# A change to a kernel

A Trainium2 kernel in raw Bass. Each change is traced through the code before it is run; then its result is given, and at the end why.

## The inputs

From the reference program:

~~~python
kernel_name = 'mk_sandwich_d1_jaxref_r4_9cf318'
~~~

The reference program's inputs, by name, type and shape:

~~~text
L0_attn_x: float32 [4, 1024, 256]
L0_attn_ln_w: float32 [256]
L0_attn_ln_b: float32 [256]
L0_attn_uv_w: float32 [1152, 256]
L0_attn_uv_b: float32 [1152]
L0_attn_gamma: float32 [2, 128]
L0_attn_beta: float32 [2, 128]
L0_attn_w: float32 [255]
L0_attn_o_w: float32 [256, 512]
L0_attn_o_b: float32 [256]
L0_ffn_ln_g: float32 [256]
L0_ffn_ln_b: float32 [256]
L0_ffn_attn_w: float32 [256, 256]
L0_ffn_attn_b: float32 [256]
L0_ffn_gate_w: float32 [256, 8]
L0_ffn_w1: float32 [8, 256, 1024]
L0_ffn_b1: float32 [8, 1024]
L0_ffn_w2: float32 [8, 1024, 256]
L0_ffn_b2: float32 [8, 256]
L0_ffn_next_w: float32 [256, 256]
L0_ffn_next_b: float32 [256]
~~~

## The kernel

This version passes the check below. Parts that the changes do not touch are left out, as marked.

~~~python
import concourse.bass as bass
from concourse import mybir
from contextlib import ExitStack
import numpy as np
f32 = mybir.dt.float32
f32r = mybir.dt.float32r
ACT = mybir.ActivationFunctionType
ALU = mybir.AluOpType
P = 128
B, T, H = 4, 1024, 256
KH = H // P
E = 512
KE = E // P
S = 128
# ... lines 15 to 17 left out
TT = T // P
# ... lines 19 to 30 left out
def is_first(n):
    return isinstance(n, int) and n == 0
# ... lines 33 to 36 left out
def wait_apart(eng, passed, *waits):
    for _, value in waits:
        eng.compute_val(value)
    eng.wait_ge(*passed)
    for sem, value in waits:
        eng.wait_ge(sem, value)
def program(nc, x, uvw, ow, w, cols, vbias, obias, cos, sin, w1, w2, aw, nw, b1, b2, nbias, out):
    bias_rows = nc.dram_tensor("bias_rows", [P, EXT], f32, kind="Internal").ap()
    x2 = nc.dram_tensor("x2_dram", [B * T, H], f32, kind="Internal").ap()
    ratios = nc.dram_tensor("ratios", [HALF], f32, kind="Internal").ap()
    ctx = ExitStack()
    with ctx:
# ... lines 49 to 133 left out
        def attn_bank(e, d):
            return M[d] if is_first(e) else M[KH + d]
        def before(e, f):
            return 0 if is_first(e) and f == 0 else KF * e + f - 1
# ... lines 138 to 147 left out
        def first_done(name):
            return first_order.index(name) + 1
# ... lines 150 to 187 left out
        x0_loaded = sem("x0_loaded")
# ... lines 189 to 197 left out
        x1_ready = sem("x1_ready")
# ... lines 199 to 217 left out
        q_ready = sem("q_ready")
        k_ready = sem("k_ready")
        v_biased = sem("v_biased")
        v_staged = sem("v_staged")
        v_ready = sem("v_ready")
# ... lines 223 to 265 left out
        ratio_ready = sem("ratio_ready")
        ratio_stored = sem("ratio_stored")
        ratio_loaded = sem("ratio_loaded")
        l5_ready = sem("l5_ready")
        etr_done = sem("etr_done")
        x4T_ready = sem("x4T_ready")
# ... lines 272 to 293 left out
        def _(sp):
            uvw_v = uvw.rearrange("(k p) n -> p k n", p=P)
            sp.dma_start(xin[:, 0:2, :], xh_v[0, 0, :, 0:2, :]).then_inc(x0_loaded, 16)
            sp.dma_start(xin[:, 2:TH, :], xh_v[0, 0, :, 2:TH, :]).then_inc(x2_loaded, 16)
            sp.dma_start(uvw_raw[:, :, 2 * E:], uvw_v[:, :, 2 * E:]).then_inc(uvw_b_loaded, 16)
            sp.dma_start(xin[:, TH:, :], xh_v[0, 1]).then_inc(xin_loaded, 16)
            sp.dma_start(uvw_raw[:, :, 0:E], uvw_v[:, :, 0:E]).then_inc(uvw_u_loaded, 16)
            sp.dma_start(cosT[:, :], cos).then_inc(rope_loaded, 16)
            sp.dma_start(sinT[:, :], sin).then_inc(rope_loaded, 16)
            sp.wait_ge(row_built, 4)
            sp.dma_start(bias_rows, row).then_inc(row_stored, 16)
            sp.dma_start(ob_row[:, :], obias.partition_broadcast(P)).then_inc(ob_loaded, 16)
            sp.wait_ge(row_stored, 16)
            sp.dma_start(bias[:, SKEW0:SKEW1],
                         bass.AP(tensor=bias_rows.tensor, offset=P - 1, ap=[[EXT - 1, P], [1, SKEW1 - SKEW0]])
                         ).then_inc(bias_loaded, 16)
            sp.dma_start(ow_raw, ow.rearrange("(k p) n -> p k n", p=P)).then_inc(ow_loaded, 16)
            sp.dma_start(b1c[:, :], b1).then_inc(b_loaded, 16)
            sp.dma_start(b2c[:, :], b2).then_inc(b_loaded, 16)
            sp.wait_ge(v_ready, TT)
            def half(b, h, ahead):
                sp.wait_ge(x2_stored, 32 * b + 16 * h)
                sp.dma_start(xres[:, :, :], xh_v[b, h]).then_inc(xres_loaded, 16)
                if ahead:
                    sp.wait_ge(x1_ready, TT * (b + 1))
                    sp.dma_start(xin[:, :, :], x_v[b + 1]).then_inc(xin_loaded, 16)
                sp.wait_ge(x2_ready, 2 * b + h + 1)
                sp.dma_start(x2_v[b, h], xres[:, :, :]).then_inc(x2_stored, 16)
            half(0, 0, True)
            half(0, 1, False)
            with sp.Fori(1, B - 1) as b:
                half(b, 0, True)
                half(b, 1, False)
            def load_x(e):
                sp.wait_ge(l5_ready, e)
                for m in range(2):
                    sp.dma_start(xf[:, 2 * m:2 * m + 2, :], xe_v[m, e]).then_inc(xf_loaded, 16)
            def store_ratio(e):
                sp.wait_ge(ratio_ready, e + 1)
                with nc.allow_non_contiguous_dma(reason="512 floats, one for each token"):
                    sp.dma_start(ratios_v, ratio[:, :, 0]).then_inc(ratio_stored, 16)
            def load_ratio(e):
                wait_apart(sp, (x0_loaded, 16), (ratio_stored, 16 * (e + 1)), (x4T_ready, 2 * e))
                sp.dma_start(ratio_row[:, :], ratios.partition_broadcast(P)).then_inc(ratio_loaded, 16)
            def load_w1(e):
                sp.wait_ge(w1_ready, NQ * e)
                sp.dma_start(w1_raw[:, :, :], w1_v[e]).then_inc(w1_loaded, 16)
            def load_w2(e):
                sp.wait_ge(w2_ready, NQ * e)
                sp.dma_start(w2_raw[:, :, :], w2_v[e]).then_inc(w2_loaded, 16)
            def load_residual(e):
                sp.wait_ge(out_stored, 32 * e)
                for m in range(2):
                    sp.dma_start(xr[:, 2 * m:2 * m + 2, :], xe_v[m, e]).then_inc(xr_loaded, 16)
            def store(e):
                sp.wait_ge(out_ready, e + 1)
                for m in range(2):
                    sp.dma_start(out_v[m, e], xr[:, 2 * m:2 * m + 2, :]).then_inc(out_stored, 16)
            def load_half(h):
                sp.wait_ge(x2_stored, 32 * (B - 1) + 16 * h)
                sp.dma_start(xres[:, :, :], xh_v[B - 1, h]).then_inc(xres_loaded, 16)
            def store_half(h):
# ... lines 356 to 369 stand in the diff
            store_ratio(0)
            load_ratio(0)
# ... lines 372 to 390 stand in the diff
            store(0)
            load_residual(1)
            load_ratio(3)
            with sp.Fori(2, NX - 2) as e:
                load_x(e + 2)
                load_w1(e + 1)
                load_w2(e + 1)
                store_ratio(e + 2)
                store(e - 1)
                load_residual(e)
                load_ratio(e + 2)
            load_w1(NX - 1)
            load_w2(NX - 1)
            store(NX - 3)
            load_residual(NX - 2)
            store(NX - 2)
            load_residual(NX - 1)
            for t in range(TH):
                sp.wait_ge(out_ready, NX + t)
                sp.dma_start(out_v[t // 2, NX - 1, :, t % 2, :], xr[:, t, :]).then_inc(out_stored, 16)
            sp.wait_ge(out_stored, 32 * (NX - 1) + 16 * TH)
        @block.gpsimd
        def _(pool):
            nc.gpsimd.memset(ident[:, :], 0.0).then_inc(ident_steps, 1)
            nc.gpsimd.memset(eps[:, :, :], EPS)
            nc.gpsimd.memset(zero[:, :, :], 0.0)
            nc.gpsimd.memset(mhalf[:, :, :], -0.5).then_inc(mhalf_set, 1)
            pool.wait_ge(ident_steps, 1)
            nc.gpsimd.affine_select(out=ident[:, :], in_=ident[:, :], compare_op=ALU.not_equal, fill=1.0,
                                    base=0, pattern=[[-1, P]], channel_multiplier=1).then_inc(ident_steps, 1)
            pool.wait_ge(mhalf_set, 1)
            def normalise(c, h):
                pool.wait_ge(stats_ready, 2 * c + h - 1)
                pool.wait_ge(x1_ready, TT * c)
# ... lines 425 to 467 left out
            def shortcut(b):
                if is_first(b):
                    pool.wait_ge(ob_loaded, 16)
                for t in range(TT):
                    pool.wait_ge(x1_ready, TT * b + t + 1)
# ... lines 473 to 478 left out
            def rope_k_affine(c, h):
                wait_apart(pool, (rope_loaded, 32),
                           (base_ready, 2 * c + h + 1),
                           (k_ready, 2 * c + h))
# ... lines 483 to 495 left out
            def k_low(c, h):
                cs = slice(h * HALF, (h + 1) * HALF)
                pool.wait_ge(k_hi_ready, 2 * c + h + 1)
                nc.gpsimd.tensor_tensor(k_lo[:, cs], tk[:, :], k_hi[:, cs].bitcast(f32), ALU.subtract
                                        ).then_inc(k_ready, 1)
# ... lines 501 to 532 left out
                rates(c - 1, 1)
                k_low(c, 1)
                finish(c - 1, 1)
            def stage2(b, ahead):
                shortcut(b)
                if ahead:
                    for h in range(NH):
                        normalise(b + 1, h)
                        normalise_once(b + 1, h)
                else:
                    factors(0)
                    factors(1)
                rates(b, 0)
                if ahead:
                    finish(b, 0)
            def factors(e):
                pool.wait_ge(xstats_ready, e + 1)
                pool.wait_ge(l5_ready, e)
                pool.wait_ge(ratio_stored, 16 * e)
                n = 7 * e
                var = xmv[:, :, 1:2]
                nc.gpsimd.tensor_tensor(e1[:, :, :], var, eps[:, 0:TH, :], ALU.add).then_inc(eln_steps, 1)
                nc.gpsimd.tensor_tensor(e5[:, :, :], zero[:, 0:TH, :], xmv[:, :, 0:1], ALU.subtract
                                        ).then_inc(eln_steps, 1)
                pool.wait_ge(eln_steps, n + 2)
                nc.gpsimd.tensor_tensor(e3[:, :, :], e1[:, :, :], eps[:, 0:TH, :], ALU.mult).then_inc(eln_steps, 1)
                pool.wait_ge(eln_steps, n + 3)
                nc.gpsimd.tensor_tensor(e3[:, :, :], e3[:, :, :], var, ALU.add).then_inc(eln_steps, 1)
                pool.wait_ge(eln_steps, n + 4)
                nc.gpsimd.tensor_tensor(e4[:, :, :], e3[:, :, :], mhalf[:, 0:TH, :], ALU.pow).then_inc(eln_steps, 1)
                nc.gpsimd.tensor_tensor(e2[:, :, :], e1[:, :, :], mhalf[:, 0:TH, :], ALU.pow).then_inc(eln_steps, 1)
                pool.wait_ge(eln_steps, n + 6)
                nc.gpsimd.tensor_tensor(e6[:, :, :], e5[:, :, :], e4[:, :, :], ALU.mult).then_inc(e4_ready, 1)
# ... lines 566 to 577 stand in the diff
            def w2_low(e, q):
                ks = slice(q * WQ2, (q + 1) * WQ2)
                pool.wait_ge(w2_hi_ready, NQ * e + q + 1)
                nc.gpsimd.tensor_tensor(w2_lo[:, ks, :], w2_raw[:, ks, :], w2_hi[:, ks, :].bitcast(f32),
                                        ALU.subtract).then_inc(w2_ready, 1)
            def expert(e, first, last, ahead):
                if first:
                    w2_low(e, 0)
                    w2_low(e, 1)
                    finish(B - 1, 0)
                w2_low(e, 2)
# ... lines 589 to 599 stand in the diff
                    w2_low(e + 1, 1)
            first_rate(0)
            first_rate(1)
            pool.wait_ge(uvw_v_hi, 1)
            nc.gpsimd.tensor_tensor(uvw_lo[:, 1, E:2 * E], uvw_raw[:, 1, E:2 * E], uvw_hi[:, 1, E:2 * E].bitcast(f32),
                                    ALU.subtract).then_inc(uvw_v_split, 1)
            bias_row()
            first_rate(2)
            pool.wait_ge(uvw_u_hi, 1)
            nc.gpsimd.tensor_tensor(uvw_lo[:, :, 0:E], uvw_raw[:, :, 0:E], uvw_hi[:, :, 0:E].bitcast(f32),
                                    ALU.subtract).then_inc(uvw_u_split, 1)
            first_shortcut_rates()
            pool.wait_ge(rope_loaded, 32)
            pool.wait_ge(col_loaded, 16)
            pool.wait_ge(first_ready, 6)
            first_stage1()
            stage2(0, True)
            stage1(1)
            with pool.Fori(1, B - 1) as b:
                stage2(b, True)
                stage1(b + 1)
            stage2(B - 1, False)
            expert(0, True, False, True)
            expert(1, False, False, True)
            with pool.Fori(2, NX - 2) as e:
                expert(e, False, False, True)
            expert(NX - 2, False, False, False)
            expert(NX - 1, False, True, False)
            for t in range(TH):
                pool.wait_ge(gstats_ready, NX + t)
                nc.gpsimd.tensor_tensor(g1[:, t, :], gmv[:, t, 1:2], eps[:, t, :], ALU.add).then_inc(gfin_steps, 1)
                pool.wait_ge(gfin_steps, NX + t)
                nc.gpsimd.tensor_tensor(g2[:, t, :], g1[:, t, :], mhalf[:, t, :], ALU.pow).then_inc(g2_ready, 1)
        @block.scalar
        def _(act):
# ... lines 635 to 639 left out
            def xn(c, m):
                h, k = m // KH, m % KH
                act.wait_ge(tr_done, 4 * c + m + 1)
                if m < 2:
                    act.wait_ge(v_ready, TT * c)
# ... lines 645 to 699 left out
            def kn_high(b, n):
                act.wait_ge(kn_staged, 16 * b + n + 1)
                if n >= KR:
                    act.wait_ge(kv_done, 16 * b + n - KR + 1)
                nc.scalar.activation(kn_hi[:, n % KR, :], kt[:, n % 2, :], ACT.Copy).then_inc(kn_hi_ready, 1)
# ... lines 705 to 718 left out
            def u_tile(c, i):
                h, e = i // KE, i % KE
                act.wait_ge(uv_done, 18 * c + 2 + 2 * i + 2)
                act.wait_ge(acc_read, 8 * c)
                bank = W[(3 + 2 * i) % 4] if i < TT - 1 else A[3]
                nc.scalar.activation(u[:, e, h * HALF:(h + 1) * HALF], bank[:, :], ACT.Silu,
                                     bias=col[:, C_UVB + e:C_UVB + e + 1]).then_inc(u_ready, 1)
# ... lines 726 to 728 left out
                nc.scalar.activation(dst[:, h * HALF:(h + 1) * HALF], src[:, :], ACT.Copy).then_inc(ready, 1)
            def first_stage1():
                act.wait_ge(uvw_u_split, 1)
                act.wait_ge(uvw_b_split, 1)
                act.wait_ge(uvw_v_split, 2)
                first_v_tile(0)
                first_v_tile(1)
                first_v_tile(2)
                first_xn(2)
                first_base_half(0)
                first_u_tile(0)
                first_u_tile(1)
                first_v_tile(3)
                high(0, 0, q_staged, tq, q_hi, q_hi_ready)
                first_u_tile(2)
                first_u_tile(3)
                first_v_tile(4)
                high(0, 0, k_staged, tk, k_hi, k_hi_ready)
                first_v_tile(5)
                first_base_half(1)
                first_u_tile(4)
                first_u_tile(5)
                kn_high(0, 0)
                first_v_tile(6)
                first_u_tile(6)
                first_u_tile(7)
                first_v_tile(7)
            def stage1(c):
                for e in range(KE - 1):
                    o_high(c - 1, 1, e)
                base_half(c, 0)
                o_high(c - 1, 1, KE - 1)
# ... lines 761 to 772 stand in the diff
                    if i == 3:
                        high(c, 1, q_staged, tq, q_hi, q_hi_ready)
                    if i == 5:
                        anorm(c - 1, 1)
                        high(c, 1, k_staged, tk, k_hi, k_hi_ready)
            def shortcut(b, t):
                if t == 0:
                    act.wait_ge(r1_ready, 2 * b + 2)
                    act.wait_ge(x2_ready, 2 * b)
                nc.scalar.activation(x1o[:, t, :], xin[:, t, :], ACT.Identity, bias=nmr[:, t, :],
                                     scale=r1[:, t, :]).then_inc(x1_ready, 1)
            def stage2(b, ahead):
                for n in range(16):
                    if n:
                        kn_high(b, n)
                    if n == 1 and is_first(b):
                        high(0, 1, k_staged, tk, k_hi, k_hi_ready)
                    if n in (1, 2):
                        for t in range(TH):
                            shortcut(b, (n - 1) * TH + t)
                    if n == 3 and is_first(b):
                        act.wait_ge(ow_loaded, 16)
                        nc.scalar.activation(ow_hi[:, :, :], ow_raw, ACT.Copy).then_inc(ow_hi_ready, 1)
                    if n == 4 and is_first(b):
                        high(0, 1, q_staged, tq, q_hi, q_hi_ready)
                    if n == 9:
                        for e in range(KE):
                            o_high(b, 0, e)
                    if n == 15 and ahead:
                        anorm(b, 0)
                    if not ahead:
                        if n == 4:
                            nc.scalar.activation(warm[:, :], zero[:, 0, :], ACT.Gelu)
                            act.wait_ge(aw_loaded, 16)
                            nc.scalar.activation(aw_hi[:, :, :], aw_raw[:, :, :], ACT.Copy).then_inc(small_hi, 1)
                        if 5 <= n < 5 + NQ:
                            w1_high(0, n - 5)
                        if n == 7:
                            inner(0)
                        if n == 12:
                            turned(0, 0)
                            turned(0, 1)
                    if not ahead:
                        continue
                    if n == 8:
                        hat(b + 1, 0)
                    if n == 9:
                        xn(b + 1, 0)
                        xn(b + 1, 1)
                    if n == 10:
                        hat(b + 1, 1)
                    if n == 14:
                        xn(b + 1, 2)
                        xn(b + 1, 3)
# ... lines 827 to 832 stand in the diff
                last.then_inc(l5_ready, 1)
            def turned(e, k):
                act.wait_ge(etr_done, 2 * e + k + 1)
                act.wait_ge(attn_done, 2 * e)
                act.wait_ge(l5T_ready, 2 * e)
                if is_first(e):
                    act.wait_ge(v_ready, TT * B)
                    act.wait_ge(q_ready, 2 * B)
                    act.wait_ge(k_ready, 2 * B)
                gain, shift = col[:, C_FG + k:C_FG + k + 1], col[:, C_FB + k:C_FB + k + 1]
                nc.scalar.activation(l5_hi[:, k, :], turn_bank(e, k)[:, :], ACT.Identity, bias=shift, scale=gain)
                nc.scalar.activation(l5T[:, k, :], turn_bank(e, k)[:, :], ACT.Identity, bias=shift, scale=gain
                                     ).then_inc(l5_staged, 1)
            def xa_high(e, d):
                act.wait_ge(xa_staged, 2 * e + d + 1)
                act.wait_ge(up_done, KF * e)
                nc.scalar.activation(xa_hi[:, d, :], xa[:, d, :], ACT.Copy).then_inc(xa_hi_ready, 1)
            def hidden(e, f):
                act.wait_ge(up_done, KF * e + f + 1)
                if f >= HR or not (is_first(e)):
                    act.wait_ge(down_done, KF * e + f - HR + 1)
                act.wait_ge(h_ready, before(e, f))
                b = b1c[:, bass.ds(e * KF + f, 1)]
                nc.scalar.activation(h_hi[:, f % HR, :], HB[f % 2][:, :], ACT.Gelu, bias=b)
                nc.scalar.activation(h32[:, f % 2, :], HB[f % 2][:, :], ACT.Gelu, bias=b).then_inc(h_staged, 1)
            def y_high(e, d):
                act.wait_ge(next_done, 2 * e)
                act.wait_ge(y_ready, 2 * e)
                if d == 0:
                    act.wait_ge(y_done, e + 1)
                else:
                    act.wait_ge(down_done, KF * (e + 1))
# ... lines 865 to 879 left out
            def expert(e, first, last, ahead):
                for f in range(KF):
                    hidden(e, f)
                    if f == 0 and first:
                        o_high(B - 1, 1, KE - 1)
                    if f == 0 and not first:
                        w2_high(e, 1)
                    if f == 1 and first:
# ... lines 888 to 890 left out
                    if f == 1:
                        if not first:
                            w1_high(e, 2)
                        w2_high(e, 2)
                    if f == 2:
                        if not first:
# ... lines 897 to 900 left out
                    if f == 3 and first:
                        act.wait_ge(nw_loaded, 16)
                        nc.scalar.activation(nw_hi[:, :, :], nw_raw[:, :, :], ACT.Copy).then_inc(small_hi, 1)
                    if f == 3 and not first:
# ... lines 905 to 955 left out
        def _(dve):
            def stats(c, h):
# ... lines 958 to 961 left out
                wait_apart(dve, (x0_loaded, 16), (stats_raw, 2 * c + h - 1))
# ... lines 963 to 993 left out
            def first_v_bias(i):
                dve.wait_ge(uv_done, first_done(f"v{i}"))
                if i >= 4:
                    dve.wait_ge(v_ready, i - 3)
                nc.vector.tensor_tensor(spare[i % 4], first_bank[f"v{i}"][:, :], vb_row[:, :], ALU.add
                                        ).then_inc(v_biased, 1)
            def first_v_low(i):
                dve.wait_ge(v_staged, i + 1)
                nc.vector.tensor_tensor(v_lo[:, i, :], spare[i % 4], v_hi[:, i, :].bitcast(f32),
                                        ALU.subtract).then_inc(v_ready, 1)
# ... lines 1004 to 1023 left out
            def residual(b, h, r):
                j = 2 * h + r
                dve.wait_ge(proj_done, 4 * b + j + 1)
                if j == 0:
                    dve.wait_ge(x1o_ready, b + 1)
                pair = x1o[:, 2 * j:2 * j + 2, :].rearrange("p t d -> p (t d)")
                nc.vector.tensor_tensor(pair, W[2 + r][:, :], pair, ALU.add).then_inc(a_ready, 1)
            def astats(b, h):
                dve.wait_ge(a_ready, 4 * b + 2 * h + 2)
                for t in range(TH):
                    last = nc.vector.bn_stats(araw6[:, t, :], x1o[:, h * TH + t, :])
                last.then_inc(astats_raw, 1)
                dve.wait_ge(x2_ready, 2 * b + h)
                wait_apart(dve, (x0_loaded, 16), (astats_raw, 2 * b + h + 1))
                for t in range(TH):
                    last = nc.vector.bn_aggr(amv[:, t, :], araw6[:, t, :])
                last.then_inc(astats_ready, 1)
# ... lines 1041 to 1047 left out
            def rope_q(c, h):
                dve.wait_ge(base_ready, 2 * c + h + 1)
                dve.wait_ge(q_ready, 2 * c + h)
# ... lines 1051 to 1067 left out
            def v_bias(c, i):
                dve.wait_ge(uv_done, 18 * c + 2 + 2 * i + 1)
                dve.wait_ge(xn_ready, 4 * c)
                dve.wait_ge(v_ready, TT * c + max(i - 1, 0))
# ... lines 1072 to 1074 left out
            def v_low(c, i):
                dve.wait_ge(v_staged, TT * c + i + 1)
                nc.vector.tensor_tensor(v_lo[:, i, :], stage[:, i % 2, :], v_hi[:, i, :].bitcast(f32),
                                        ALU.subtract).then_inc(v_ready, 1)
# ... lines 1079 to 1093 left out
            def first_stage1():
# ... lines 1095 to 1098 left out
                                        uvw_hi[:, :, 2 * E:].bitcast(f32), ALU.subtract).then_inc(uvw_b_split, 1)
                first_v_bias(1)
                first_v_bias(2)
                first_v_low(0)
                first_v_bias(3)
                first_v_low(1)
                first_v_low(2)
                first_xn_low(2)
                dve.wait_ge(rope_loaded, 32)
                rope_q(0, 0)
                first_v_low(3)
                rope_q_sum(0, 0)
                first_v_bias(4)
                low(0, 0, q_hi_ready, tq, q_hi, q_lo, q_ready)
                first_v_bias(5)
                first_v_low(4)
                first_v_bias(6)
                first_v_low(5)
                first_v_bias(7)
                dve.wait_ge(bias_loaded, 16)
                dve.wait_ge(flat_built, 2)
                scaled(0, 0)
                squared(0, 0)
                scaled(0, 1)
                kn_low(0, 0)
            def stage1(c):
                gate(c - 1, 1)
                gate_low(c - 1, 1)
                v_bias(c, 0)
                rope_q(c, 0)
                v_bias(c, 1)
                rope_q_sum(c, 0)
# ... lines 1131 to 1139 stand in the diff
                astats(c - 1, 1)
                rope_q_sum(c, 1)
                v_bias(c, 4)
                v_low(c, 3)
                low(c, 1, q_hi_ready, tq, q_hi, q_lo, q_ready)
                v_bias(c, 5)
                v_low(c, 4)
                v_bias(c, 6)
                v_low(c, 5)
                scaled(c, 0)
                squared(c, 0)
                v_bias(c, 7)
                kn_low(c, 0)
                scaled(c, 1)
            def stage2(b, ahead):
                for n in range(16):
                    if n:
                        squared(b, n)
                        if n == 9:
                            gate(b, 0)
# ... lines 1160 to 1170 stand in the diff
                        rope_q_sum(0, 1)
                    if n == 4 and is_first(b):
                        dve.wait_ge(ow_hi_ready, 1)
                        nc.vector.tensor_tensor(ow_lo[:, :, :], ow_raw, ow_hi[:, :, :].bitcast(f32),
                                                ALU.subtract).then_inc(ow_split, 1)
                        low(0, 1, q_hi_ready, tq, q_hi, q_lo, q_ready)
                    if n == 9:
                        gate_low(b, 0)
                    if n == (11 if ahead else 10):
                        residual(b, 0, 0)
                        residual(b, 0, 1)
                    if not ahead:
                        if n == 10:
                            dve.wait_ge(small_hi, 1)
                            nc.vector.tensor_tensor(aw_lo[:, :, :], aw_raw[:, :, :], aw_hi[:, :, :].bitcast(f32),
# ... lines 1186 to 1205 stand in the diff
                    if n == 5:
                        dve.wait_ge(xin_loaded, 16 * (b + 2))
                        stats(b + 1, 0)
                    if n == 6:
                        stats(b + 1, 1)
                    if n == 10:
                        xn_low(b + 1, 0)
                        xn_low(b + 1, 1)
                if ahead:
                    xn_low(b + 1, 2)
                    xn_low(b + 1, 3)
            def xstats(e):
                dve.wait_ge(eln_steps, 7 * e)
                dve.wait_ge(l5_ready, e)
                dve.wait_ge(xf_loaded, 32 * (e + 1))
                for t in range(TH):
                    last = nc.vector.bn_stats(xraw6[:, t, :], xf[:, t, :])
                last.then_inc(xstats_raw, 1)
                wait_apart(dve, (xf_loaded, 32), (xstats_raw, e + 1))
                for t in range(TH):
                    last = nc.vector.bn_aggr(xmv[:, t, :], xraw6[:, t, :])
                last.then_inc(xstats_ready, 1)
            def gnorm(e):
                dve.wait_ge(g2_ready, e + 1)
                for t in range(TH):
                    last = nc.vector.tensor_scalar(g[:, t, :], g[:, t, :], gmv[:, t, 0:1], g2[:, t, :],
                                                   ALU.subtract, ALU.mult)
                last.then_inc(gn_ready, 1)
            def l5_low(e, k):
                dve.wait_ge(l5_staged, 2 * e + k + 1)
                nc.vector.tensor_tensor(l5_lo[:, k, :], l5T[:, k, :], l5_hi[:, k, :].bitcast(f32),
                                        ALU.subtract).then_inc(l5T_ready, 1)
            def x4_turned(e, k):
                dve.wait_ge(l5_staged, 2 * e + k + 1)
                dve.wait_ge(ratio_loaded, 16 * (e + 1))
# ... lines 1241 to 1251 left out
                                            ALU.subtract).then_inc(xa_ready, 1)
            def h_low(e, f):
                dve.wait_ge(h_staged, KF * e + f + 1)
                nc.vector.tensor_tensor(h_lo[:, f % HR, :], h32[:, f % 2, :], h_hi[:, f % HR, :].bitcast(f32),
                                        ALU.subtract).then_inc(h_ready, 1)
            def y_low(e, d):
                dve.wait_ge(y_staged, 2 * e + d + 1)
                nc.vector.scalar_tensor_tensor(y_lo[:, d, :], Y[d][:, :], b2c[:, bass.ds(e * KH + d, 1)],
                                               y_hi[:, d, :].bitcast(f32), ALU.add, ALU.subtract
                                               ).then_inc(y_ready, 1)
            def next_bias(e, r):
                dve.wait_ge(next_done, 2 * e + r + 1)
                nc.vector.tensor_tensor(g[:, 2 * r:2 * r + 2, :].rearrange("p t d -> p (t d)"), M[2 + r][:, :],
                                        nb_row[:, :, :].rearrange("p t d -> p (t d)"), ALU.add
                                        ).then_inc(g_biased, 1)
            def gstats(e):
                dve.wait_ge(g_ready, 2 * e + 2)
                for t in range(TH):
                    last = nc.vector.bn_stats(graw6[:, t, :], g[:, t, :])
                last.then_inc(gstats_raw, 1)
                wait_apart(dve, (xf_loaded, 32), (gstats_raw, e + 1))
                for t in range(TH):
                    last = nc.vector.bn_aggr(gmv[:, t, :], graw6[:, t, :])
                last.then_inc(gstats_ready, 1)
            def w1_low(e, q):
                ns = slice(q * WQ1, (q + 1) * WQ1)
                dve.wait_ge(w1_hi_ready, NQ * e + q + 1)
                nc.vector.tensor_tensor(w1_lo[:, :, ns], w1_raw[:, :, ns], w1_hi[:, :, ns].bitcast(f32),
                                        ALU.subtract).then_inc(w1_ready, 1)
            def expert(e, first, last, ahead):
                for f in range(KF):
                    if f == KF - 1 and not last:
# ... lines 1284 to 1289 stand in the diff
                    if f == 2 and first:
                        residual(B - 1, 1, 0)
                        residual(B - 1, 1, 1)
                        astats(B - 1, 1)
                    if f == 2 and not first:
                        w1_low(e, 3)
                        dve.wait_ge(out_ready, e - 1)
                        next_bias(e - 1, 0)
                        next_bias(e - 1, 1)
                    if f == 4 and first:
                        last_anorm(1)
                        dve.wait_ge(small_hi, 2)
                        nc.vector.tensor_tensor(nw_lo[:, :, :], nw_raw[:, :, :], nw_hi[:, :, :].bitcast(f32),
                                                ALU.subtract).then_inc(small_split, 1)
                    if f == 3 and not first:
                        gstats(e - 1)
                    if f == 3 and not last:
                        l5_low(e + 1, 0)
                        l5_low(e + 1, 1)
                        x4_turned(e + 1, 0)
                        x4_turned(e + 1, 1)
                    if f == 5 and ahead:
                        xstats(e + 2)
                    if f == 6 and not first:
                        gnorm(e - 1)
                    if f == 6 and not last:
                        w1_low(e + 1, 0)
                if not last:
                    xa_sum(e + 1, 1)
                    xa_low(e + 1)
                y_low(e, 0)
                if not last:
                    w1_low(e + 1, 1)
                    y_low(e, 1)
            dve.wait_ge(x0_loaded, 16)
# ... lines 1325 to 1389 left out
        def _(pe):
# ... lines 1391 to 1513 left out
            def scores(b, n):
                h, j = n // TT, n % TT
                if n == 0:
                    pe.wait_ge(q_ready, 2 * b + 1)
                    pe.wait_ge(k_ready, 2 * b + 1)
                    pe.wait_ge(v_biased, TT * b + 6 - is_first(b))
                elif n == 1 and is_first(b):
# ... lines 1521 to 1525 left out
                if n == TH:
                    pe.wait_ge(k_ready, 2 * b + 2)
                if n == TT:
                    pe.wait_ge(q_ready, 2 * b + 2)
# ... lines 1530 to 1532 left out
            def attend(b, n):
                h, j = n // TT, n % TT
                pe.wait_ge(kn_ready, 16 * b + n + 1)
                if h == 0:
                    pe.wait_ge(v_ready, TT * b + j + 1)
                for e in range(KE):
# ... lines 1539 to 1542 left out
                    if n == 0 and is_first(b):
# ... lines 1544 to 1553 left out
            def stage2(b, ahead):
                for n in range(16):
# ... lines 1556 to 1558 left out
                    if n == 9:
                        pe.wait_ge(o_ready, 8 * b + KE)
                        pe.wait_ge(ow_split, 1)
                        if ahead:
# ... lines 1563 to 1565 left out
                    if not ahead and n == 11:
# ... lines 1567 to 1569 left out
                    if not ahead and n == 13:
                        pe.wait_ge(small_split, 1)
                        attn(0)
                    if ahead and n == 8:
                        if is_first(b):
# ... lines 1575 to 1577 left out
                    if ahead and n == 12:
# ... lines 1579 to 1588 left out
            def attn(e):
                pe.wait_ge(l5T_ready, 2 * (e + 1))
                if is_first(e):
# ... lines 1592 to 1598 left out
            def up(e, f):
# ... lines 1600 to 1604 left out
                if is_first(e) and f < 2:
# ... lines 1606 to 1615 left out
                    pe.wait_ge(w2_ready, NQ * e + f // 2 + 1)
                pe.wait_ge(h_ready, KF * e + f + 1)
                for d in range(KH):
                    ds = slice(d * P, (d + 1) * P)
                    last = product(nc, Y[d][:, :], w2_hi[:, f, ds], w2_lo[:, f, ds], h_hi[:, f % HR, :],
                                   h_lo[:, f % HR, :], f == 0, False)
                last.then_inc(down_done, 1)
            def down_last(e, d):
                ds = slice(d * P, (d + 1) * P)
                for f in (KF - 2, KF - 1):
                    if d == 0:
                        pe.wait_ge(w2_ready, NQ * e + NQ)
                        pe.wait_ge(h_ready, KF * e + f + 1)
                    last = product(nc, Y[d][:, :], w2_hi[:, f, ds], w2_lo[:, f, ds], h_hi[:, f % HR, :],
                                   h_lo[:, f % HR, :], False, f == KF - 1)
                    if d == KH - 1:
                        last.then_inc(down_done, 1)
                if d == 0:
                    last.then_inc(y_done, 1)
            def next_tile(out, t):
                ts = slice(t * P, (t + 1) * P)
                for k in range(KH):
                    last = product(nc, out, y_hi[:, k, ts], y_lo[:, k, ts], nw_hi[:, k, :], nw_lo[:, k, :],
                                   k == 0, k == KH - 1)
                return last
            def next_layer(e):
                pe.wait_ge(y_ready, 2 * (e + 1))
                for r in range(2):
                    for s in range(2):
                        last = next_tile(M[2 + r][:, s * H:(s + 1) * H], 2 * r + s)
                    last.then_inc(next_done, 1)
            def expert(e, first, last, ahead):
# ... lines 1648 to 1653 stand in the diff
                        if not first:
                            pe.wait_ge(g_biased, 2 * e)
                        attn(e + 1)
                    if f == 2 and first:
                        pe.wait_ge(o_ready, 8 * B)
                        pe.wait_ge(xa_staged, 2)
                        projection(B - 1, 1, 0)
# ... lines 1661 to 1668 stand in the diff
                        turn(e + 1, 0)
                        turn(e + 1, 1)
                down_last(e, 0)
                down_last(e, 1)
                if not last:
                    up(e + 1, 0)
            pe.wait_ge(ident_steps, 2)
            warm_up(16)
            first_transposes(0)
            warm_up(4)
            first_transposes(1)
            warm_up(2)
            first_stage1()
            stage2(0, True)
            stage1(1)
            with pe.Fori(1, B - 1) as b:
                stage2(b, True)
                stage1(b + 1)
            stage2(B - 1, False)
            expert(0, True, False, True)
            pe.wait_ge(small_split, 2)
            expert(1, False, False, True)
            with pe.Fori(2, NX - 2) as e:
                expert(e, False, False, True)
            expert(NX - 2, False, False, False)
            expert(NX - 1, False, True, False)
            for t in range(TH):
                pe.wait_ge(y_ready, 2 * NX + t // 2)
                next_tile(M[t][:, 0:H], t).then_inc(next_done, 1)
def kernel(**inputs):
    import numpy as np
    import concourse.bacc as bacc
# ... lines 1701 to 1740 left out
    result = run_bass_kernel_spmd(nc, [fed], core_ids=[0])
    return result.results[0]["out"].reshape(B, T, H)
~~~

## The check

Each version is built for the chip and then run in the instruction-level simulator with its race detector on. The run must end, and the outputs must be finite and agree with the reference within bounds. A version can fail by a data race, a semaphore race, a deadlock, NaN or inf, wrong values, a read of memory that it has not written, or a refusal by the build. The simulator fills memory that was never written with NaN and refuses most reads of bytes that still belong to an earlier tile.

## Change 1, to the kernel above

~~~diff
--- before.py
+++ after.py
@@ -356,14 +356,12 @@
                 sp.wait_ge(x2_ready, 2 * (B - 1) + h + 1)
                 sp.dma_start(x2_v[B - 1, h], xres[:, :, :]).then_inc(x2_stored, 16)
             load_half(0)
-            sp.wait_ge(x1_ready, TT * B)
             sp.wait_ge(uv_done, 18 * B)
-            sp.wait_ge(v_ready, TT * B)
-            sp.wait_ge(q_ready, 2 * B)
-            sp.wait_ge(k_ready, 2 * B)
             sp.dma_start(aw_raw[:, :, :], aw.rearrange("(k p) n -> p k n", p=P)).then_inc(aw_loaded, 16)
             load_x(0)
             sp.dma_start(w1_raw[:, :, :], w1_v[0]).then_inc(w1_loaded, 16)
+            sp.wait_ge(q_ready, 2 * B)
+            sp.wait_ge(k_ready, 2 * B)
             for r in range(2):
                 sp.dma_start(nb_row[:, r, :], nbias.partition_broadcast(P)).then_inc(nb_loaded, 16)
             load_x(1)
@@ -372,19 +370,19 @@
             sp.wait_ge(qk_done, 16 * B)
             sp.dma_start(w2_raw[:, :, :], w2_v[0]).then_inc(w2_loaded, 16)
             sp.dma_start(nw_raw[:, :, :], nw.rearrange("(k p) n -> p k n", p=P)).then_inc(nw_loaded, 16)
-            store_half(0)
             store_ratio(1)
-            load_half(1)
             load_w1(1)
             load_ratio(1)
             load_x(2)
+            store_half(0)
+            load_half(1)
             load_w2(1)
+            store_ratio(2)
             store_half(1)
             load_residual(0)
-            store_ratio(2)
+            load_ratio(2)
             sp.wait_ge(x2_stored, 32 * B)
             load_x(3)
-            load_ratio(2)
             load_w1(2)
             load_w2(2)
             store_ratio(3)
@@ -566,12 +564,13 @@
                 nc.gpsimd.tensor_tensor(e7[:, :, :], e3[:, :, :], e4[:, :, :], ALU.mult).then_inc(eln_steps, 1)
                 pool.wait_ge(eln_steps, n + 7)
                 nc.gpsimd.tensor_tensor(ratio[:, :, :], e7[:, :, :], e2[:, :, :], ALU.mult).then_inc(ratio_ready, 1)
-            def result(e):
+            def result_rate(e):
                 pool.wait_ge(gstats_ready, e + 1)
                 n = e
                 nc.gpsimd.tensor_tensor(g1[:, :, :], gmv[:, :, 1:2], eps[:, 0:TH, :], ALU.add).then_inc(gfin_steps, 1)
                 pool.wait_ge(gfin_steps, n + 1)
                 nc.gpsimd.tensor_tensor(g2[:, :, :], g1[:, :, :], mhalf[:, 0:TH, :], ALU.pow).then_inc(g2_ready, 1)
+            def result(e):
                 pool.wait_ge(gn_ready, e + 1)
                 pool.wait_ge(xr_loaded, 32 * (e + 1))
                 nc.gpsimd.tensor_tensor(xr[:, :, :], xr[:, :, :], g[:, :, :], ALU.add).then_inc(out_ready, 1)
@@ -589,11 +588,13 @@
                 if first:
                     rates(B - 1, 1)
                 w2_low(e, 3)
+                if not first:
+                    result_rate(e - 1)
+                if ahead:
+                    factors(e + 2)
                 if first:
                     finish(B - 1, 1)
-                if ahead:
-                    factors(e + 2)
-                if not first:
+                else:
                     result(e - 1)
                 if not last:
                     w2_low(e + 1, 0)
@@ -761,12 +762,14 @@
                 u_tile(c, 0)
                 base_half(c, 1)
                 for i in range(TT):
+                    if i == 6:
+                        kn_high(c, 0)
+                    if i == 7:
+                        u_tile(c, i)
                     v_tile(c, i)
                     if i == 0:
                         high(c, 0, q_staged, tq, q_hi, q_hi_ready)
-                    if i == 6:
-                        kn_high(c, 0)
-                    if i:
+                    if 0 < i < 7:
                         u_tile(c, i)
                     if i == 1:
                         high(c, 0, k_staged, tk, k_hi, k_hi_ready)
@@ -827,6 +830,8 @@
             def inner(e):
                 act.wait_ge(e4_ready, e + 1)
                 act.wait_ge(etr_done, 2 * e)
+                if is_first(e):
+                    act.wait_ge(x1_ready, TT * B)
                 for t in range(TH):
                     last = nc.scalar.activation(l5[:, t, :], xf[:, t, :], ACT.Identity, bias=e6[:, t, :],
                                                 scale=e4[:, t, :])
@@ -1131,9 +1136,9 @@
                 v_low(c, 0)
                 residual(c - 1, 1, 0)
                 low(c, 0, q_hi_ready, tq, q_hi, q_lo, q_ready)
+                residual(c - 1, 1, 1)
                 rope_q(c, 1)
                 v_low(c, 1)
-                residual(c - 1, 1, 1)
                 v_bias(c, 2)
                 v_bias(c, 3)
                 v_low(c, 2)
@@ -1160,11 +1165,10 @@
                         if n < 15:
                             scaled(b, n + 1)
                         kn_low(b, n)
-                    if n in (1, 2):
-                        if is_first(b):
-                            first_v_low(n + 5)
-                        else:
-                            v_low(b, n + 5)
+                    if n in (1, 2) and is_first(b):
+                        first_v_low(n + 5)
+                    if n in (3, 4) and not is_first(b):
+                        v_low(b, n + 3)
                     if n == 2 and is_first(b):
                         rope_q(0, 1)
                     if n == 3 and is_first(b):
@@ -1186,20 +1190,20 @@
                                                     ALU.subtract).then_inc(small_split, 1)
                         if n == 5:
                             xstats(0)
-                        if n in (6, 11, 12, 14):
-                            w1_low(0, (6, 11, 12, 14).index(n))
+                        if n in (6, 7, 8, 11):
+                            w1_low(0, (6, 7, 8, 11).index(n))
                         if n == 13:
                             l5_low(0, 0)
                             l5_low(0, 1)
                             x4_turned(0, 0)
                             x4_turned(0, 1)
-                        if n == 14:
+                        if n == 12:
                             xstats(1)
                         if n == 15:
                             xa_sum(0, 0)
                             xa_sum(0, 1)
                             xa_low(0)
-                    if n == (13 if ahead else 14):
+                    if n == 13 and ahead:
                         astats(b, 0)
                     if not ahead:
                         continue
@@ -1284,6 +1288,8 @@
                         xa_sum(e + 1, 0)
                     h_low(e, f)
                     if f == 0 and first:
+                        astats(B - 1, 0)
+                    if f == 1 and first:
                         last_anorm(0)
                     if f == 1 and not first:
                         w1_low(e, 2)
@@ -1648,6 +1654,8 @@
                 if first:
                     up(e, 0)
                 for f in range(KF):
+                    if f == 2 and not first:
+                        next_layer(e - 1)
                     if f:
                         up(e, f)
                     if f == KF - 1 and not last:
@@ -1661,8 +1669,6 @@
                         projection(B - 1, 1, 1)
                     if f >= 2:
                         down(e, f - 2)
-                    if f == 2 and not first:
-                        next_layer(e - 1)
                     if f == 3 and not last:
                         if first:
                             pe.wait_ge(a_ready, 4 * B)
~~~

### Trace

1. Hunks in order.
- SP setup: the `x1_ready` and `v_ready` waits before `aw_raw` go. The `q_ready` and `k_ready` waits move behind the `xf` and `w1_raw` loads.
- SP middle: `store_half(0)` and `load_half(1)` move behind `load_x(2)`. `store_ratio(2)` moves ahead of `store_half(1)`, and `load_ratio(2)` ahead of `load_x(3)`.
- Pool: `result` is split into `result_rate` and `result`. `factors(e + 2)` now precedes `finish(B - 1, 1)`.
- ACT: `kn_high(c, 0)` moves before `v_tile(c, 6)`, `u_tile(c, 7)` before `v_tile(c, 7)`, and `inner(0)` gains an `x1_ready` wait.
- DVE: `residual(c - 1, 1, 1)` is earlier. `v_low` 6 and 7 move to n = 3, 4 for b > 0. `w1_low(0, 1..3)` and `xstats(1)` are earlier. `astats(B - 1, 0)` goes to expert 0, f = 0, and `last_anorm(0)` to f = 1.
- PE: `next_layer(e - 1)` moves before `up(e, 2)`.

2. SP setup. Removed: `x1_ready` 32 and `v_ready` 32. Kept: `uv_done` 72, and `x2_stored` 96 through `load_half(0)`. Could `load_x(0)` now overwrite `xin` before the shortcut reads it at n = 1, 2? That turns on whether `xf` shares bytes with `xin`, and the allocations are left out. The printed hint is that `inner` gains `act.wait_ge(x1_ready, TT * B)` before it writes `l5`, and `turned` already waits `v_ready`, `q_ready` and `k_ready` before `l5_hi` and `l5T`. The guards therefore stand at the writers that the old SP waits covered transitively. `nb_row` still follows `q_ready` and `k_ready`. `w2_raw` follows `qk_done` 64. No printed line shows a conflict, and the omitted layout stays the largest unknown.

3. Can the added ACT wait hang? Value 32 comes from ACT's own shortcuts: `for t in range(TH)` at n = 1 and n = 2 gives 8 per batch, 32 over four. `inner(0)` runs at n = 7, after them.

4. `v_low` for b > 0. At n = 3 and 4 the index n + 3 gives 6 and 7, so each tile is still made once. `attend(b, 6)` needs `v_ready` 8b + 7 and `attend(b, 7)` needs 8b + 8. DVE reaches n = 3 and 4 with scores up to about tile 5. Does PE put `scores(b, 4)` behind `attend(b, 6)`? An attend needs `kn_ready` of its own tile, so scores come first. `v_bias(c, 7)` needs 8c + 6, supplied by `v_low(c, 5)` ahead of it. The next `v_bias(c + 1, 0)` needs 8(c + 1), long supplied.

5. ACT stage 1. `kn_high(c, 0)` waits `kn_staged` 16c + 1. DVE gives it after `v_low(c, 5)`, which needs `v_tile(c, 5)`, already issued by ACT. PE's first score waits `v_biased` 8c + 6, that is tiles 0 to 5, with no demand for `v_tile(c, 6)`. The order matches `first_stage1`, where `kn_high(0, 0)` stands before `first_v_tile(6)`. `u_tile(c, 7)` waits `uv_done` 18c + 18 and reads `A[3]`; `v_low(6)` is only called in stage 2, so nothing DVE owes in stage 1 hangs on `v_tile(c, 7)`. PE's tile-7 lines are left out.

6. DVE `residual(c - 1, 1, 1)` reads `W[3]` after `proj_done` 4(c - 1) + 4. The steps it passes are `rope_q(c, 1)` and `v_low(c, 1)`. The projection needs `o_ready`, and `gate_low(c - 1, 1)` is earlier on DVE. `u_tile(c, 0)`, which frees `W[3]`, needs neither passed step. The next user of the bank gets `a_ready` sooner, not later.

7. Last stage 2. `w1_low(0, 0..3)` at n = 6, 7, 8, 11 needs `w1_high` from ACT n = 5, 6, 7, 8. `inner(0)` at ACT n = 7 needs `e4_ready` 1, from `factors(0)` fed by `xstats(0)` at DVE n = 5. `xstats(1)` at n = 12 needs `l5_ready` 1, `eln_steps` 7 and `xf_loaded` 64; SP issues `load_x(1)` once `inner(0)` is done. All point backwards.

8. Does `rates(B - 1, 0)` on Pool now hang? It stands after `factors(1)`, and `astats(B - 1, 0)` runs in expert 0 at f = 0 after `h_low(0, 0)`. That needs only `up(0, 0)` and `hidden(0, 0)`. PE's first `w2_ready` demand is `down(0, 0)` at f = 2, and the residuals for half 1 follow at DVE f = 2. `last_anorm(0)` at f = 1 comes after the statistics. `finish(B - 1, 0)` then gives `x2_ready` 7, which `astats(B - 1, 1)` waits for at f = 2; its residual half 0 was loaded early. The chain closes.

9. SP middle. `load_x(2)` waits `l5_ready` 2, from `inner(1)`, which must precede `l5_low(1, 0)` at DVE f = 3. `store_half(0)` waits 7, and `load_half(1)` waits `x2_stored` 112. `last_anorm(1)` at f = 4 sits behind no demand of that chain. `load_w2(1)` waits `w2_ready` 4, which Pool gives before `factors(2)`. `store_ratio(2)` waits `ratio_ready` 3: `xstats(2)` at DVE f = 5 needs `xf_loaded` 96, already requested. Then `finish(B - 1, 1)` gives 8 for `store_half(1)`. Pool and SP agree.

10. Does `load_x(2)` read DRAM rows not yet stored? The view `xe_v` is left out. With 16 chunks of 256 rows, batch 3 is chunks 12 to 15; for index 2 either a split by m (chunks 2 and 10) or by e (4 and 5) stays below 12. SP has waited 96, the full count of batches 0 to 2, a count no partial completion of a later DMA can fill because none is issued. `load_ratio(2)` keeps `ratio_stored` 48 and `x4T_ready` 4, both available at expert 0.

11. Pool split. For e = 1, `result_rate(0)` needs `gstats_ready` 1 at DVE f = 3; `factors(3)` needs `xstats(3)` at f = 5; `gnorm(0)` at f = 6 gets `g2_ready`. In the middle, e = 4 needs 4, f = 5, then 4. At e = 7, `result_rate(6)` and `result(6)` run without `factors`. Each `gfin_steps` value stays e + 1.

12. PE. `next_layer(e - 1)` waits `y_ready` 2e, made by `y_low` at the end of the previous DVE trip, so not behind `up(e, 2)`. It writes `M[2]` and `M[3]`; `xa_low(e)` precedes those `y_low` calls on DVE, so `xa_sum` has read the banks. The later `next_bias` feeds `g_biased`, waited for before `attn(e + 1)`. No `HB` or `Y` bank is touched.

13. No printed line shows a cycle, a repeated count or an unguarded read. The riskiest access is the early `xf` and `aw_raw` load on SP, beside data of the last batch. Its printed closer is `uv_done` 72; a hidden overlap would be a data race. The forecast is a pass.

Verdict before the run: it passes the check (chance of passing: 73 in 100).

### Result

The version failed with a data race.

~~~text
RaceCondition: Single-core race (core 0)
WRITE(ratios) without proper synchronization with prior op READ(ratios) that updates ratio_loaded to 16, but this WRITE only waited on ratio_loaded >= 0. Both are SDMA packets (numbered per (queue, engine) ring, over the whole run, in the order their producers registered them): prior is packets on HWDGE queue of SP (qSPDynamicHW) engines 0,1,2,3,4,5,6,7,8,9,10,11,12,13,14,15 (#38 on engine 0); current is packets on HWDGE queue of SP (qSPDynamicHW) engines 0,1,2,3,4,5,6,7,8,9,10,11,12,13,14,15 (#41 on engine 0): the two DMAs spray these bytes over their engines differently (or the simulator doe [cut]
Prior Instruction I-170 :  SP DMACopy wait:S[x4T_ready]>=0 out=[dt.float32@ratio_row_65_set:[[512, 128], [1, 512]]] in=[dt.float32@ratios_set:[[0, 128], [1, 512]]] queue=qSPDynamicHW mode=Copy oob_is_err=True cce_op=AluOpType.bypass single_packet=False ant_dge_precooked=True  update:S[ratio_loaded]+=16
Current Instruction I-175 :  SP DMACopy wait:S[ratio_ready]>=2 out=[dt.float32@ratios_set:[[1, 128], [128, 4], [1, 1]]] in=[dt.float32@ratio_set:[[4, 128], [1, 4], [1, 1]]] queue=qSPDynamicHW mode=Copy oob_is_err=True cce_op=AluOpType.bypass single_packet=False ant_dge_precooked=True  update:S[ratio_stored]+=16
~~~

## Trying a fix

The prior read, waiting `x4T_ready` 0, is `load_ratio(0)`; its completion makes `ratio_loaded` 16. The current write, waiting `ratio_ready` 2, is `store_ratio(1)`, ordered behind no count of `ratio_loaded`. The message is cut inside its remark on engines. Before, `xstats(1)` at n = 14 followed `x4_turned(0, ...)` at n = 13, which waits `ratio_loaded` 16, so `factors(1)` and `ratio_ready` 2 came after the read; `store_half(0)` on SP, waiting `x2_ready` 7, gave a second path. The change moves `xstats(1)` to n = 12 and `store_half(0)` behind `store_ratio(1)`, which cuts both. `store_ratio(1)` needs its own wait for 16. Later stores need none: `x4_turned(e + 1)` at f = 3 precedes `xstats(e + 2)` at f = 5. Waiting there keeps both moves.

~~~diff
--- before.py
+++ after.py
@@ -371,4 +371,5 @@
             sp.dma_start(w2_raw[:, :, :], w2_v[0]).then_inc(w2_loaded, 16)
             sp.dma_start(nw_raw[:, :, :], nw.rearrange("(k p) n -> p k n", p=P)).then_inc(nw_loaded, 16)
+            sp.wait_ge(ratio_loaded, 16)
             store_ratio(1)
             load_w1(1)
~~~

The full count 16 means that every engine of `load_ratio(0)` has finished before SP issues the write. That load is already queued on SP and depends on nothing behind the new wait, so no cycle arises; the next increment, `load_ratio(1)`, follows the wait on SP. The remaining risk is a second fault in expert 0 or later: the rows behind `load_x(2)`, the moved `next_layer`, or a left-out layout. A pass is likelier than not. Chance of passing: 77 in 100.

The patched version passed the check.

The run passes and bears out the cause: with the wait for 16 before `store_ratio(1)`, no race is reported, and both moves stay; the patched version was not run on a chip. This is a cure by a completion count. SP now holds that store and the loads queued behind it until the broadcast has landed. No other printed store needs the wait. The other hunks passed together; none was tested alone.

## Why change 1 failed

The deciding rule is from the Trainium skill's page on DMA: nothing orders DMAs across the 16 engines, and only the full semaphore count shows completion. Within one engine's queue a later write does follow an earlier read, so the split over engines matters here. Before the change either of the two paths through `x4_turned(0, k)` was enough protection; that `x2_ready` 7 follows `astats(B - 1, 0)` rests on the left-out lines of `rates`, `last_anorm` and `finish`. A chip could broadcast chunk 1's ratios for chunk 0; how often was not measured.

The trace in hindsight. Step 7 holds as a check for a hang but missed the fault. It treated `xstats(1)` at n = 12 only as a question of hanging ("All point backwards") and listed its own waits, `l5_ready`, `eln_steps` and `xf_loaded`. It did not ask what order was lost by moving it ahead of `x4_turned(0, 0)`, though `dve.wait_ge(ratio_loaded, 16 * (e + 1))` is printed there and was the only printed wait on that semaphore before the patched version.

Step 9 discussed `store_half(0)` and `store_ratio(2)` but never asked what `store_ratio(1)` overwrites or who had finished reading it. Step 8 rightly needed only the check for a cycle: the `astats` move still follows `x4_turned(0, k)` on DVE, and the second cover was lost by the SP move of `store_half(0)`, which is step 9's matter. Following `ratio_ready` 2 back through `factors(1)` to `xstats(1)` would have shown no `ratio_loaded` wait on the path.

Step 13 looked for "an unguarded read" and so passed over an unguarded write; the access that it called riskiest was not the one that failed, and its forecast of a pass was false.

To carry over. When a step of any engine or a DMA moves ahead of another, list the waits that the old order carried to each reused buffer. For every rewrite of bytes that a DMA has read, trace a path back to a full completion count that shows that read finished, unless each byte is rewritten by a later packet in the same ring as its read.
